# A change to a kernel

A Trainium2 kernel in raw Bass. Each change is traced through the code before it is run; then its result is given, and at the end why.

## The inputs

The reference program's inputs, by name, type and shape:

~~~text
L0_attn_x: float32 [2, 1024, 128]
L0_attn_W_q: float32 [128, 128]
L0_attn_W_k: float32 [128, 128]
L0_attn_W_v: float32 [128, 128]
L0_attn_W_o: float32 [128, 128]
L0_ffn_ln_gamma: float32 [128]
L0_ffn_ln_beta: float32 [128]
L0_ffn_fc1_q: int32 [128, 512]
L0_ffn_fc1_scales: float32 [1, 512]
L0_ffn_fc1_bias: float32 [512]
L0_ffn_fc2_q: int32 [512, 128]
L0_ffn_fc2_scales: float32 [4, 128]
L0_ffn_fc2_bias: float32 [128]
L1_attn_ln_gamma: float32 [128]
L1_attn_ln_beta: float32 [128]
L1_attn_Wq: float32 [128, 128]
L1_attn_bq: float32 [128]
L1_attn_Wk: float32 [128, 128]
L1_attn_bk: float32 [128]
L1_attn_Wv: float32 [128, 128]
L1_attn_bv: float32 [128]
L1_attn_Wo: float32 [128, 128]
L1_attn_bo: float32 [128]
L1_attn_mu: float32 [1, 1, 1, 1]
L1_ffn_w_gate: int32 [384, 128]
L1_ffn_w_up: int32 [384, 128]
L1_ffn_w_down: int32 [128, 384]
L2_attn_norm1_g: float32 [128]
L2_attn_norm1_b: float32 [128]
L2_attn_qkv_w: float32 [384, 128]
L2_attn_proj_w: float32 [128, 128]
L2_attn_proj_b: float32 [128]
L2_attn_norm2_g: float32 [128]
L2_attn_norm2_b: float32 [128]
L2_attn_fc1_w: float32 [512, 128]
L2_attn_fc1_b: float32 [512]
L2_attn_fc2_w: float32 [128, 512]
L2_attn_fc2_b: float32 [128]
L2_ffn_gate_w: float32 [16, 128]
L2_ffn_gate_bias: float32 [16]
L2_ffn_gate_proj: float32 [16, 176, 128]
L2_ffn_up_proj: float32 [16, 176, 128]
L2_ffn_down_proj: float32 [16, 128, 176]
L2_ffn_shared_gate_w: float32 [352, 128]
L2_ffn_shared_up_w: float32 [352, 128]
L2_ffn_shared_down_w: float32 [128, 352]
L3_attn_Wq: float32 [128, 128]
L3_attn_bq: float32 [128]
L3_attn_Wk: float32 [128, 128]
L3_attn_bk: float32 [128]
L3_attn_Wv: float32 [128, 128]
L3_attn_bv: float32 [128]
L3_attn_Wo: float32 [128, 128]
L3_attn_bo: float32 [128]
L3_ffn_Wr: float32 [128, 8]
L3_ffn_br: float32 [8]
L3_ffn_W1: float32 [8, 128, 512]
L3_ffn_b1: float32 [8, 512]
L3_ffn_W2: float32 [8, 512, 128]
L3_ffn_b2: float32 [8, 128]
~~~

## The kernel

This version passes the check below. Parts that the changes do not touch are left out, as marked.

~~~python
import concourse.bass as bass
from concourse import mybir
from contextlib import ExitStack
F32 = mybir.dt.float32
BF16 = mybir.dt.bfloat16
F32R = mybir.dt.float32r
I32 = mybir.dt.int32
ALU = mybir.AluOpType
ACT = mybir.ActivationFunctionType
AX = mybir.AxisListType
P = 128
D = 128
B = 2
S = 1024
TOK = B * S
NT = TOK // P
CH = 512
# ... lines 18 to 23 left out
KT = S // P
QH = S // CH
# ... lines 26 to 37 left out
E2, I2, NS2 = 16, 176, 2
R2 = 25
HID2 = E2 * I2
# ... lines 41 to 51 left out
def sandwich(nc, x, w, cols, rows, rope, fc1q, fc2q, s2row, l1int, l2fc, r2w, r2b, moe2,
             r3b, moe3a, moe3b, consts, out):
    ctx = ExitStack()
    with ctx:
        def sb(name, shape, dt=F32):
            return ctx.enter_context(nc.sbuf_tensor(name, shape, dt))
        def sem(name):
            return ctx.enter_context(nc.semaphore(name))
# ... lines 60 to 84 left out
        ident = sb("ident", [P, P])
# ... lines 86 to 96 left out
        PS = ctx.enter_context(nc.psum_tensor("PS", [P, 8 * CH], F32))
        def bank(i, a=0, b=CH):
            return PS[:, i * CH + a:i * CH + b]
        Yp = PS[:, 4 * CH:8 * CH]
# ... lines 101 to 138 left out
        wx = nc.dram_tensor("wx", (E2, TOK), F32, kind="Internal").ap()
# ... lines 140 to 145 left out
        v_own = sem("v_own")
# ... lines 147 to 208 left out
        def dve_y(dve, own, e, c):
            e.wait_y(dve, c)
            if e.add is not None:
                own.wait()
                own.link(dve.scalar_tensor_tensor(out=chunk(XH, c), in0=bank(e.y_at[c]), scalar=e.add,
                                                  in1=chunk(XH, c), op0=ALU.mult, op1=ALU.add))
            dve_stats(dve, own, STY, MVY[:, e.slot], e.y_tile, c).then_inc(y_var, 1)
# ... lines 216 to 244 left out
        def dve_edge(dve, own, e, before=lambda c: None):
            for s in range(NC + 1):
                if s < NC:
                    before(s)
                if e.norm_y and s < NC:
                    dve_y(dve, own, e, s)
# ... lines 251 to 291 left out
        def act_turned(act, e, c):
            act.wait_ge(xt_ready, e.n_x(c))
            src = bank(e.t_at[c])
            if e.split:
                act.activation(chunk(XH, c), src, ACT.Copy)
                ins = act.activation(chunk(hR, c), src, ACT.Copy)
            elif e.bias is None:
                ins = act.activation(chunk(hT, c), src, ACT.Copy)
# ... lines 300 to 315 left out
        def pe_turn_x(pe, e, c):
            pe.wait_ge(xn_ready, e.n_x(c))
            for t in tiles(c):
                ins = pe.transpose(bank(e.t_at[c], t % TPC * D, t % TPC * D + D), tile(XN, t), ident[:, :])
# ... lines 320 to 326 left out
        A = {}
# ... lines 328 to 332 left out
        sems(1, COMMON + "fill s_mm s_act mul pv ot ot_free")
# ... lines 334 to 362 left out
        def pe_values(pe, L, c, vbias):
            if vbias is not None:
                pe_bias(pe, bank(4 + c), vbias, D)
            for t in tiles(c):
                dst = PS[:, 4 * CH + t * D:4 * CH + (t + 1) * D]
# ... lines 368 to 370 left out
        def act_values(act, L, c):
# ... lines 372 to 374 left out
            act.activation(dst[:, c // QH, :, k0:k0 + TPC, :],
                           bank(4 + c).rearrange("p (k g e) -> p g k e", k=TPC, g=HG), ACT.Copy)\
# ... lines 377 to 436 left out
        def act_part0(act, L, c):
            src, dst = QKF[c % 2], qk_parts(c)
            for m in range(2):
                act.wait_ge(A[L, "qf"], 2 * c + m + 1)
                act.activation(dst[m][:, 0], src[m], ACT.Copy).then_inc(A[L, "part0"], 1)
        def act_part1(act, L, c):
            src, dst = QKF[c % 2], qk_parts(c)
            for m in range(2):
                act.wait_ge(A[L, "res"], 2 * c + m + 1)
                act.activation(dst[m][:, 1], src[m], ACT.Copy).then_inc(A[L, "part1"], 1)
# ... lines 447 to 494 left out
        def pe_turn_out(pe, L, c, at):
            for t in tiles(c):
                ins = pe.transpose(bank(at, t % TPC * D, t % TPC * D + D), tile(AT, t), ident[:, :])
# ... lines 498 to 502 left out
        def pe_y(pe, t, pairs, bias, at=4 * CH, ready=None):
            dst = PS[:, at + t * D:at + (t + 1) * D]
            if bias is not None and t % TPC == 0:
                pe_bias(pe, PS[:, at + t * D:at + t * D + CH], bias, D)
# ... lines 507 to 511 left out
        def act_attention_end(act, L, at):
            for c in (2, 3):
                act.wait_ge(A[L, "aT"], c + 1)
                act.activation(chunk(hT, c), bank(at[c - 2]), ACT.Copy).then_inc(A[L, "aTs"], 1)
# ... lines 516 to 542 left out
        def pe_max(pe, slots, m):
# ... lines 544 to 555 left out
            for x in range(2):
                r = slice(64 * x, 64 * x + ROWS)
                ins = pe.matmul(PS[:, slot(k, x):slot(k, x) + n], q[r, p, qt * P:qt * P + P],
                                key[r, p, hi * CH:hi * CH + n], start=True, stop=not diag)
            for half in range(2 if diag else 0):
                at = n - P + half * 64
                for x in range(2):
                    r = slice(64 * x, 64 * x + 64)
                    ins = pe.matmul(PS[:, slot(k, x) + at:slot(k, x) + at + 64], MASKQ[half][r, :], EYE64[r, :],
                                    start=False, stop=half == 1)
            ins.then_inc(A[0, "a_mm"], 1)
        def dve_max(dve, slots, m):
# ... lines 568 to 575 left out
            src = PS[:, slot(k, 0):slot(k, 0) + 2 * CH].rearrange("p (x n) -> p x n", x=2)[:, :, 0:max_cols(j)]
# ... lines 577 to 590 left out
        def pe_max_turn(pe, slots, g):
# ... lines 592 to 594 left out
            pe.transpose(PS[:, slot(k, 0):slot(k, 0) + CH].bitcast(BF16)[0:NROW, 0:P],
                         NB[g % 2][:, :, :].rearrange("p t n -> p (t n)"), identb[:, :]).then_inc(A[0, "a_mm"], 1)
        def dve_max_rows(dve, slots, g):
# ... lines 598 to 601 left out
            dve.tensor_copy(MT[:, :], PS[:, slot(k, 0):slot(k, 0) + CH].bitcast(BF16)[0:NROW, 0:P])\
# ... lines 603 to 640 left out
        def pe_weighted(pe, t, part):
# ... lines 642 to 655 left out
            for h in range(HG):
                ins = pe.matmul(PS[32 * h:32 * h + VC, 6 * CH + a:6 * CH + b], Vg[g % 2][:, kt, h, :],
# ... lines 658 to 660 left out
        def act_out0(act, n):
# ... lines 662 to 665 left out
            act.activation(OS[:, :], bank(6), ACT.Copy).then_inc(A[0, "o_sb"], 1)
        def pe_out0(pe, slots, n):
# ... lines 668 to 670 left out
            for i in range(TPC):
                ins = pe.transpose(PS[:, slot(k, 0) + i * P:slot(k, 0) + i * P + P], OS[:, i * P:i * P + P],
                                   ident[:, :])
            ins.then_inc(A[0, "a_mm"], 1)
        def dve_out0(dve, slots, n):
# ... lines 676 to 678 left out
            v = PS[:, slot(k, 0):slot(k, 0) + CH].rearrange("p (i h e) -> p i h e", i=TPC, h=HG)
# ... lines 680 to 705 left out
        def dve_beside_attend0(dve, own, g, s):
# ... lines 707 to 714 left out
            if g == 7 and s in (1, 2):
                dve_y(dve, own, e, s - 1)
# ... lines 717 to 843 left out
        def pe_weighted1(pe, hf, kt):
# ... lines 845 to 850 left out
            for h in range(HG):
                f = HG * kt + h
                ins = pe.matmul(PS[32 * h:32 * h + VC, 6 * CH:7 * CH], Vg[g % 2][:, kt, h, :],
                                EX[:, f * CH:f * CH + CH], start=kt == 0, stop=kt == KT - 1)
            ins.then_inc(A[1, "pv"], 1)
        def pe_out1(pe, hf):
# ... lines 857 to 859 left out
            for i in range(TPC):
                ins = pe.transpose(bank(7, i * P, i * P + P), OS[:, i * P:i * P + P], ident[:, :])
            ins.then_inc(A[1, "ot"], 1)
# ... lines 863 to 897 left out
        def dve_beside_gated(dve, own, hf):
# ... lines 899 to 902 left out
            if hf in (10, 11):
                dve_y(dve, own, edges[3], hf - 10)
# ... lines 905 to 912 left out
        def act_gated(act):
            act.wait_ge(mu_rows, 1)
            act.activation(EMU, col("mu"), ACT.Exp).then_inc(mu_rows, 1)
            for n in range(4 * NG):
                hf, qh, second = n // 2, n // 2 % 2, n % 2
                for j in range(NTILE):
# ... lines 919 to 933 left out
                    act.activation(dst, PS[:, (v % 2) * GRP * CH:((v % 2) * GRP + b - a) * CH],
# ... lines 935 to 953 left out
        def dve_gated(dve, own):
            dve.wait_ge(A[1, "part2"], 2 * NC)
            dve_quotient_begin(dve, own, 0)
            for hf in range(QH * NG):
# ... lines 958 to 971 left out
                if hf:
                    dve.wait_ge(A[1, "ot"], hf)
                dve.tensor_copy(OS[:, :], bank(6)).then_inc(A[1, "o_sb"], 1)
                dve.wait_ge(A[1, "ot"], hf + 1)
# ... lines 976 to 1034 left out
        R2W = arena(3328, E2)
        R2B = arena(3344, E2)
# ... lines 1037 to 1224 left out
        def pe_linear_turn(pe, c):
            pe.wait_ge(A[4, "o"], 2 * c + 2)
            for t in tiles(c):
                ins = pe.transpose(bank(c % 2, t % TPC * D, t % TPC * D + D), tile(XN, t), ident[:, :])
# ... lines 1229 to 1318 left out
        def act_linear(act, c):
            for i in range(3):
# ... lines 1321 to 1323 left out
                if i:
                    t = TPC * c + 2 * (i - 1)
                    act.activation(VF[:, t:t + 2, 0:D], pair_view(src, 1), ACT.Copy)
# ... lines 1327 to 1348 left out
        def act_linear_turned(act, c):
            act.wait_ge(A[4, "aT"], c + 1)
            act.activation(chunk(hT, c), bank(c % 2), ACT.Copy).then_inc(A[4, "aTs"], 1)
# ... lines 1352 to 1444 left out
        VGF = VG_ALL[:, :, :, :, :].rearrange("p a k h e -> p (a k h e)")
# ... lines 1446 to 1461 left out
        def act_lin_features(act, c, part):
# ... lines 1463 to 1474 left out
            act.activation(t1, src[:, :, 0:D], ACT.Exp)
            act.activation(t2, src[:, :, 0:D], ACT.Relu).then_inc(A[6, "exp"], 1)
            if c == 2 and part == 0:
                act.wait_ge(A[6, "kv"], 1)
            t = TPC * c % KT + 2 * part
            act.activation(VF6[:, t:t + 2, :], src[:, :, D:2 * D], ACT.Copy).then_inc(A[6, "vf"], 1)
        def dve_lin_features(dve, c, part):
            b = c % QH
            if part == 0:
                dve.wait_ge(A[6, "exp"], 3 * c + 1)
                if c == 2:
                    dve.wait_ge(A[7, "htl"], 2)
                dve.scalar_tensor_tensor(out=QF6[:, b * CH:b * CH + CH], in0=TA6[0], scalar=1.0, in1=TA6[1],
                                         op0=ALU.min, op1=ALU.add).then_inc(A[6, "feat"], 1)
            t1, t2 = [x[:, 0:256] for x in (TA6 if part else TB6)]
            at = b * CH + part * 256
            dve.wait_ge(A[6, "exp"], 3 * c + 2 + part)
            dve.scalar_tensor_tensor(out=KF6[:, at:at + 256], in0=t1, scalar=1.0, in1=t2,
                                     op0=ALU.min, op1=ALU.add).then_inc(A[6, "feat"], 1)
        def pe_lin_kv(pe, b):
            pe.wait_ge(A[6, "feat"], 6 * b + 6)
            pe.wait_ge(A[6, "vf"], 4 * b + 4)
            for k in range(KT):
                ins = pe.matmul(bank(7, 0, D), KF6[:, k * D:k * D + D], VF6[:, k, :], start=k == 0, stop=k == KT - 1)
            ins.then_inc(A[6, "kv"], 1)
        def dve_lin_kv(dve, b):
            dve.wait_ge(A[6, "kv"], b + 1)
            if b:
                dve.wait_ge(A[6, "aT"], QH * b)
            dve.tensor_tensor(KVB6, bank(7, 0, D), BLOCKM, ALU.mult).then_inc(A[6, "kvb"], 1)
        def pe_lin_out(pe, b):
            pe.wait_ge(A[6, "kvb"], b + 1)
            for c in range(QH * b, QH * b + QH):
                k = c % QH
                pe.matmul(bank(6 + k), KVB6, QF6[:, k * CH:k * CH + CH], start=True, stop=True)\
                  .then_inc(A[6, "aT"], 1)
        def pe_lin_proj(pe, b):
            for c in range(QH * b, QH * b + QH):
                pe.wait_ge(A[6, "aTs"], c + 1)
                for t in tiles(c):
                    pe_y(pe, t, [(tile(hT, t), W[:, WM["o3"], :])], RW["bo3"], at=(6 + c % QH - c) * CH)
        def act_lin_out(act, b):
            for c in range(QH * b, QH * b + QH):
                act.wait_ge(A[6, "aT"], c + 1)
                act.activation(chunk(hT, c), bank(6 + c % QH), ACT.Copy).then_inc(A[6, "aTs"], 1)
        def dve_top_k(dve, own, vals, e, k, sel, best, tmp, nt=NT):
            a, b, c = tmp
            for t in range(nt):
                ins = dve.max(best[:, t, :], vals[:, t, :])
            own.link(ins)
            kth = best[:, :, k - 1:k].broadcast_to([P, nt, e])
            dve.tensor_tensor(sel, vals, kth, ALU.is_gt)
            own.link(dve.tensor_tensor(a, vals, kth, ALU.is_equal))
            own.mark(dve.tensor_reduce(out=best[:, :, 7:8], in_=sel, axis=AX.X, op=ALU.add))
        def dve_top_k_ties(dve, own, vals, e, k, sel, best, tmp, nt=NT):
            a, b, c = tmp
            own.wait()
            own.link(dve.tensor_scalar(best[:, :, 7:8], best[:, :, 7:8], -1.0, float(k), ALU.mult, ALU.add))
            src, dst, n = a, b, 1
            while n < e:
                dve.tensor_copy(dst[:, :, 0:n], src[:, :, 0:n])
                own.link(dve.tensor_tensor(dst[:, :, n:e], src[:, :, n:e], src[:, :, 0:e - n], ALU.add))
                src, dst = dst, (c if dst is b else b)
                n *= 2
            own.link(dve.tensor_tensor(dst, src, best[:, :, 7:8].broadcast_to([P, nt, e]), ALU.is_le))
            own.link(dve.tensor_tensor(dst, dst, a, ALU.mult))
            own.link(dve.tensor_tensor(sel, sel, dst, ALU.add))
        def dve_bf16_parts(dve, own, src, dst, rest, e):
            own.link(dve.tensor_copy(dst[:, :, 0, 0:e], src))
            own.link(dve.tensor_tensor(rest, src, dst[:, :, 0, 0:e], ALU.subtract))
            own.link(dve.tensor_copy(dst[:, :, 1, 0:e], rest))
            return dve.tensor_tensor(dst[:, :, 2, 0:e], rest, dst[:, :, 1, 0:e], ALU.subtract)
        def grid(at, e):
            return work(at, NT * e).rearrange("p (t e) -> p t e", e=e)
        for n in (5, 7):
            for nm in ("lg", "sc", "sc2", "cw", "cwT", "cwTs") if n == 7 else ("lg", "sc", "cw", "cwT", "cwTs", "wx"):
                A[n, nm] = sem(f"S{n}_{nm}")
        CW5 = work(7168, NT * E2).rearrange("p (t e) -> p t e", e=E2)
        WT5 = VGF[0:E2, 0:S]
        WT7 = work(7680, CH)[0:QH * E3]
# ... lines 1555 to 1560 stand in the diff
                at = t % KT * E2
                ins = pe.matmul(bank(LG5[c // QH], at, at + E2), tile(XH, t), R2W, start=True, stop=True)
            ins.then_inc(A[5, "lg"], 1)
        def act_scores5(act, b):
            act.wait_ge(A[5, "lg"], QH * b + QH)
            act.activation(SC5[:, b * KT:b * KT + KT].rearrange("p t e -> p (t e)"),
                           bank(LG5[b], 0, KT * E2), ACT.Sigmoid).then_inc(A[5, "sc"], 1)
# ... lines 1568 to 1580 stand in the diff
            return [(e, slice(a - k * P, z - k * P)) for e, a, z in cuts if a < z]
        def sp_weights_out5(sp, b):
            sp.wait_ge(A[5, "cwTs"], b + 1)
            sp.dma_start(wx[:, b * S:b * S + S], WT5).then_inc(A[5, "wx"], 16)
            sp.wait_ge(A[5, "wx"], 16 * (b + 1))
        def sp_weights5(sp, c, r):
            n = weighted(R2 * c + r)
            slot = n % len(WB5)
            if n >= len(WB5):
                k, j = divmod(n - len(WB5), R2 - SHARED5)
                sp.wait_ge(A[5, "p"], R2 * k + SHARED5 + j + 1)
            for e, part in owners(r):
                sp.dma_start(WB5[slot][part], wx[e:e + 1, c * CH:c * CH + CH].broadcast_to([part.stop - part.start, CH]))\
                  .then_inc(w5_in[slot], 16)
        def weights_landed5(c, r):
            n = weighted(R2 * c + r)
            done = [(k, j) for k in range(NC) for j in range(SHARED5, R2)][0:n + 1]
            return n % len(WB5), 16 * sum(len(owners(j)) for m, (k, j) in enumerate(done) if m % len(WB5) == n % len(WB5))
        def dve_clear5(dve, own):
            own.mark(dve.memset(SCAN5, 1.0))
            own.wait()
            own.link(dve.memset(SCAN5[:, :, 0:1], 0.0))
        SCAN5 = work(6528, KT * E2).rearrange("p (t e) -> p t e", e=E2)
        SF5, SEL5, TMP5, U5 = [grid(5376 + 128 * i, E2)[:, 0:KT] for i in range(4)]
        G5 = [work(5888 + 32 * i, KT * 4).rearrange("p (t g) -> p t g", g=4) for i in range(6)]
        CMP5 = [work(6080 + 128 * i, KT * 16).rearrange("p (t g k) -> p t g k", g=4, k=4) for i in range(2)]
        BEST5 = work(6336, KT * 8).rearrange("p (t e) -> p t e", e=8)
        ONE5 = work(6400, KT * E2).rearrange("p (t e) -> p t e", e=E2)
        def dve_route5_a(dve, own, b):
            top1, top2, low, best, gs, gr = G5
            pair = CMP5[0].rearrange("p t g k -> p (t g k)")
            hi, lo = [pair[:, 64 * i:64 * i + 64].rearrange("p (n j) -> p n j", j=2) for i in range(2)]
            flat = [x.rearrange("p t g -> p (t g)") for x in G5]
            dve.wait_ge(A[5, "sc"], b + 1)
            own.link(dve.tensor_tensor(SF5, SC5[:, b * KT:b * KT + KT],
                                       R2B.unsqueeze(1).broadcast_to([P, KT, E2]), ALU.add))
            v = SF5.rearrange("p t (g j) -> p (t g) j", j=4)
            dve.tensor_tensor(hi, v[:, :, 0:2], v[:, :, 2:4], ALU.max)
            own.link(dve.tensor_tensor(lo, v[:, :, 0:2], v[:, :, 2:4], ALU.min))
            dve.tensor_tensor(flat[0], hi[:, :, 0], hi[:, :, 1], ALU.max)
            dve.tensor_tensor(flat[1], hi[:, :, 0], hi[:, :, 1], ALU.min)
            own.link(dve.tensor_tensor(flat[2], lo[:, :, 0], lo[:, :, 1], ALU.max))
            own.link(dve.tensor_tensor(best, top2, low, ALU.max))
            own.link(dve.tensor_tensor(gs, top1, best, ALU.add))
        def dve_route5_b(dve, own, b):
            gs, gr = G5[4], G5[5]
            other = gs.unsqueeze(2).broadcast_to([P, KT, 4, 4])
            mine = gs.unsqueeze(3).broadcast_to([P, KT, 4, 4])
            more, same = CMP5
            dve.tensor_tensor(more, other, mine, ALU.is_gt)
            own.link(dve.tensor_tensor(same, other, mine, ALU.is_equal))
            for g in range(1, 4):
                ins = dve.tensor_tensor(more[:, :, g, 0:g], more[:, :, g, 0:g], same[:, :, g, 0:g], ALU.add)
            own.link(ins)
            own.link(dve.tensor_reduce(out=gr, in_=more, axis=AX.X, op=ALU.add))
            own.link(dve.tensor_scalar(gr, gr, 1.5, None, ALU.is_lt))
            own.link(dve.tensor_tensor(TMP5.rearrange("p t (g j) -> p (t g) j", j=4),
                                       SF5.rearrange("p t (g j) -> p (t g) j", j=4),
                                       gr.rearrange("p t g -> p (t g)").unsqueeze(2).broadcast_to([P, KT * 4, 4]),
                                       ALU.mult))
            for t in range(KT):
                ins = dve.max(BEST5[:, t, :], TMP5[:, t, :])
            own.mark(ins)
        def dve_route5_c(dve, own, b):
            own.wait()
            kth = BEST5[:, :, 3:4].broadcast_to([P, KT, E2])
            dve.tensor_tensor(SEL5, TMP5, kth, ALU.is_gt)
            own.link(dve.tensor_tensor(U5, TMP5, kth, ALU.is_equal))
            dve.tensor_tensor_scan(ONE5.rearrange("p t e -> p (t e)"), SCAN5.rearrange("p t e -> p (t e)"),
                                   U5.rearrange("p t e -> p (t e)"), 0.0, ALU.mult, ALU.add)
            own.link(dve.tensor_reduce(out=BEST5[:, :, 7:8], in_=SEL5, axis=AX.X, op=ALU.add))
            own.link(dve.tensor_scalar(BEST5[:, :, 7:8], BEST5[:, :, 7:8], -1.0, 4.0, ALU.mult, ALU.add))
            own.link(dve.tensor_tensor(ONE5, ONE5, BEST5[:, :, 7:8].broadcast_to([P, KT, E2]), ALU.is_le))
            own.link(dve.tensor_tensor(U5, U5, ONE5, ALU.mult))
            own.link(dve.tensor_tensor(SEL5, SEL5, U5, ALU.add))
            own.mark(dve.tensor_tensor(SEL5, SEL5, SC5[:, b * KT:b * KT + KT], ALU.mult))
        def dve_route5_d(dve, own, b):
            own.wait()
            own.link(dve.tensor_reduce(out=BEST5[:, :, 0:1], in_=SEL5, axis=AX.X, op=ALU.add))
            own.link(dve.tensor_scalar(BEST5[:, :, 0:1], BEST5[:, :, 0:1], 1e-20, None, ALU.add))
            own.link(dve.reciprocal(BEST5[:, :, 1:2], BEST5[:, :, 0:1]))
            dve.tensor_tensor(CW5[:, b * KT:b * KT + KT], SEL5, BEST5[:, :, 1:2].broadcast_to([P, KT, E2]), ALU.mult)\
               .then_inc(A[5, "cw"], 1)
        for nm in ("htl", "w", "w_own", "gm", "um", "sg", "t", "p", "hi", "h", "dm", "ot"):
            A[5, nm] = sem(f"S5_{nm}")
        LAG5 = 3
        HL5 = [work_rounded(512 * i, 512) for i in range(LAG5)]
        HD5 = [work_rounded(1536 + 512 * i, 512) for i in range(LAG5)]
        OT5 = work(3072, TOK)
        spare = KS_ALL[:, :, :, :].rearrange("p a b n -> p (a b n)").bitcast(F32)
        PR5 = [spare[:, CH * i:CH * i + CH] for i in range(2)]
        SG5 = [spare[:, CH * (2 + i):CH * (3 + i)] for i in range(2)]
        for nm in ("htl", "w", "w_own"):
            A[7, nm] = sem(f"S7_{nm}")
        def pool_split_weights(pool, stage, n, raw, hi, rest):
            pool.tensor_copy(hi, raw).then_inc(A[stage, "w_own"], 1)
            pool.wait_ge(A[stage, "w_own"], n + 1)
            pool.tensor_tensor(rest, raw, hi.bitcast(F32), ALU.subtract).then_inc(A[stage, "w"], 1)
        RP = 5
        ORDER5 = [22, 23, 24] + list(range(22))
        SHARED5 = 3
        SPLITS5 = [("g", 4), ("u", 4), ("d", 4), ("g", 0), ("u", 0), ("d", 0), ("g", 1), ("u", 1), ("d", 1),
                   ("g", 2), ("u", 2), ("d", 2), ("g", 3), ("u", 3), ("d", 3)]
        W5 = {piece: n for n, piece in enumerate(SPLITS5)}
        def weighted(i):
            c, r = divmod(i, R2)
            return (R2 - SHARED5) * c + max(0, r - SHARED5)
        def pool_split5(pool, m, k):
            raw, hi, rest = dict(g=(MG, MGH, MGL), u=(MU, MUH, MUL), d=(MD, MDH, MDL))[m]
            at = slice(k * RP * P, (k + 1) * RP * P)
            pool_split_weights(pool, 5, W5[m, k], raw[:, at], hi[:, at], rest[:, at])
        def pe_split5(pe, c, r, names):
            k = ORDER5[r] // RP
            if c == 0 and (r == 0 or ORDER5[r - 1] // RP != k):
                pe.wait_ge(A[5, "w"], max(W5[m, k] for m in names) + 1)
        def pool_rest_of_h(pool, n, c):
            pool.wait_ge(h_ready, edges[n].n_x(c))
            pool.tensor_tensor(chunk(HTL[n], c), chunk(XH, c), chunk(hR, c).bitcast(F32), ALU.subtract)\
                .then_inc(A[n, "htl"], 1)
        def pe_parts(pe, dst, w, x, start, stop):
            pe.matmul(dst, w[0], x[0], start=start, stop=False)
            pe.matmul(dst, w[0], x[1], start=False, stop=False)
            return pe.matmul(dst, w[1], x[0], start=False, stop=stop)
        def pe_hidden_parts(pe, dst, w, x, start, stop, rest_ready, n):
            pe.matmul(dst, w[0], x[0], start=start, stop=False)
            pe.matmul(dst, w[1], x[0], start=False, stop=False)
            pe.wait_ge(rest_ready, n)
            return pe.matmul(dst, w[0], x[1], start=False, stop=stop)
        def pe_turn_y(pe, e, c, src, ready, n):
            pe.wait_ge(ready, n)
            for t in tiles(c):
                ins = pe.transpose(bank(e.y_at[c], t % TPC * D, t % TPC * D + D), tile(src, t), ident[:, :])
            ins.then_inc(y_ready, 1)
        N5 = R2 * NC
        def pe_moe5(pe):
            def down(i):
# ... lines 1717 to 1724 stand in the diff
            for i in range(N5):
                c, r = divmod(i, R2)
                x = (chunk(hR, c), chunk(HTL[5], c))
                k = slice(ORDER5[r] * P, ORDER5[r] * P + P)
                if r == 0:
                    pe.wait_ge(A[5, "htl"], c + 1)
                pe_split5(pe, c, r, "gu")
                if i >= 2:
                    pe.wait_ge(A[5, "sg"], i - 1)
                pe_parts(pe, bank(i % 2), (MGH[:, k], MGL[:, k]), x, True, True).then_inc(A[5, "gm"], 1)
                if i == 0:
                    pe.wait_ge(A[5, "sc"], 1)
                elif i >= 3:
                    pe.wait_ge(A[5, "p"], i - 2)
                pe_parts(pe, bank(2 + i % 3), (MUH[:, k], MUL[:, k]), x, True, True).then_inc(A[5, "um"], 1)
                if i >= LAG5:
                    down(i - LAG5)
                pe_beside_moe5(pe, c, r)
            for i in range(N5 - LAG5, N5):
                down(i)
        def pe_beside_moe5(pe, c, r):
            if c == 0 and r == 2:
                pe_turn_weights5(pe, 0)
            if c == 0 and r == 5:
                pe.wait_ge(A[5, "cwTs"], 1)
                pe_turn_x(pe, edges[5], 2)
            if c == 0 and r == 6:
                pe_turn_x(pe, edges[5], 3)
            if c == 0 and r == 9:
                pe.wait_ge(h_ready, edges[5].n_x(3))
                pe_logits(pe, 2)
            if c == 0 and r == 10:
                pe_logits(pe, 3)
            if c == 1 and r == 1:
                pe_turn_weights5(pe, 1)
            if c and r == (11 if c == 3 else 4):
                if c == 1:
                    pe.wait_ge(A[5, "cwTs"], 2)
                if c == 3:
                    pe.wait_ge(A[7, "lgs"], 2)
                elif c == 2:
                    pe.wait_ge(A[6, "vf"], 2)
                pe_turn_y(pe, edges[6], c - 1, OT5, A[5, "ot"], c)
            if c and r == (20 if c == 3 else 11):
                pe_turn_x(pe, edges[6], c - 1)
            if c in (1, 2) and r == 13:
                pe_lin_features(pe, c - 1, 0)
            if c in (1, 2) and r == 17:
                pe_lin_features(pe, c - 1, 1)
            if c == 2 and r == 20:
                pe_lin_kv(pe, 0)
            if c == 2 and r == 22:
                pe_lin_out(pe, 0)
            if c == 3 and r == 0:
                pe_lin_proj(pe, 0)
            if c == 3 and r == 7:
                pe_turn_x(pe, edges[7], 0)
            if c == 3 and r == 8:
                pe_turn_x(pe, edges[7], 1)
            if c == 3 and r == 9:
                pe_logits7(pe, 0)
            if c == 3 and r == 10:
                pe_logits7(pe, 1)
            if c == 3 and r == 21:
                pe_turn_weights7(pe, 0)
        def act_moe5(act):
            def upper(i):
                act.wait_ge(A[5, "p"], i + 1)
                if i >= LAG5:
                    act.wait_ge(A[5, "dm"], i - LAG5 + 1)
                act.activation(HD5[i % LAG5], PR5[i % 2], ACT.Copy).then_inc(A[5, "hi"], 1)
            def out(c):
                act.wait_ge(A[5, "dm"], R2 * c + R2)
                act.activation(chunk(OT5, c), bank(5), ACT.Copy).then_inc(A[5, "ot"], 1)
            for i in range(N5):
                c, r = divmod(i, R2)
                act.wait_ge(A[5, "gm"], i + 1)
                if i >= 2 and (i - 2) % R2 < SHARED5:
                    act.wait_ge(A[5, "p"], i - 1)
                elif i >= 2:
                    act.wait_ge(A[5, "t"], weighted(i - 1))
                act.activation(SG5[i % 2], bank(i % 2), ACT.Silu).then_inc(A[5, "sg"], 1)
                if i:
                    upper(i - 1)
                if c and r == 2:
                    out(c - 1)
                act_beside_moe5(act, c, r)
# ... lines 1812 to 1818 stand in the diff
            if c == 0 and r == 4:
                act_apply(act, edges[5], 3)
            if c == 0 and r == 7:
                act_turned(act, edges[5], 2)
            if c == 0 and r == 8:
                act_turned(act, edges[5], 3)
            if c == 0 and r == 11:
                act_scores5(act, 1)
            if c == 1 and r == 1:
                act_turn_weights5(act, 1)
            if c and r == (21 if c == 3 else 12):
                act_turned(act, edges[6], c - 1)
            if c in (1, 2) and r == 14:
                act_lin_features(act, c - 1, 0)
            if c in (1, 2) and r == 18:
                act_lin_features(act, c - 1, 1)
            if c == 2 and r == 23:
                act_lin_out(act, 0)
            if c == 3 and r == 8:
                act_turned(act, edges[7], 0)
            if c == 3 and r == 9:
                act_turned(act, edges[7], 1)
            if c == 3 and r == 13:
                act_route7(act, 0, 0)
            if c == 3 and r == 16:
                act_route7(act, 0, 1)
            if c == 3 and r == 22:
                act_turn_weights7(act, 0)
        def dve_moe5(dve, own):
            def rest(i):
                dve.wait_ge(A[5, "hi"], i + 1)
                dve.tensor_tensor(HL5[i % LAG5], PR5[i % 2], HD5[i % LAG5].bitcast(F32), ALU.subtract)\
                   .then_inc(A[5, "h"], 1)
            for i in range(N5):
                c, r = divmod(i, R2)
                dve.wait_ge(A[5, "sg"], i + 1)
                gate = SG5[i % 2]
                if r >= SHARED5:
                    slot, landed = weights_landed5(c, r)
                    gate = WB5[slot]
                    dve.wait_ge(w5_in[slot], landed)
                    dve.tensor_tensor(gate, SG5[i % 2], gate, ALU.mult).then_inc(A[5, "t"], 1)
                if i:
                    rest(i - 1)
                if r >= SHARED5:
                    dve.wait_ge(A[5, "t"], weighted(i + 1))
                if i >= 2:
                    dve.wait_ge(A[5, "h"], i - 1)
                dve.wait_ge(A[5, "um"], i + 1)
                dve.tensor_tensor(PR5[i % 2], gate, bank(2 + i % 3), ALU.mult).then_inc(A[5, "p"], 1)
                dve_beside_moe5(dve, own, c, r)
            rest(N5 - 1)
        def dve_beside_moe5(dve, own, c, r):
            if c == 0 and r == 0:
                dve_x(dve, own, edges[5], 2)
            if c == 0 and r == 1:
                dve_x(dve, own, edges[5], 3)
            if c == 0 and r == 12:
                dve_route5_a(dve, own, 1)
            if c == 0 and r == 15:
                dve_route5_b(dve, own, 1)
            if c == 0 and r == 18:
                dve_route5_c(dve, own, 1)
            if c == 0 and r == 21:
                dve_route5_d(dve, own, 1)
            if c and r == (12 if c == 3 else 5):
                dve_y(dve, own, edges[6], c - 1)
            if c and r == (14 if c == 3 else 6):
                dve_x(dve, own, edges[6], c - 1)
            if c in (1, 2) and r == 15:
                dve_lin_features(dve, c - 1, 0)
            if c in (1, 2) and r == 18:
                dve_lin_features(dve, c - 1, 1)
            if c == 2 and r == 20:
                dve_lin_kv(dve, 0)
            if c == 3 and r == 0:
                dve_y(dve, own, edges[7], 0)
            if c == 3 and r == 1:
                dve_y(dve, own, edges[7], 1)
            if c == 3 and r == 2:
# ... lines 1899 to 2006 left out
        def pe_turn_weights7(pe, b):
            pe.wait_ge(A[7, "cw"], b + 1)
            for k in range(TPC):
                ins = pe.transpose(bank(6, k * P, k * P + P)[0:QH * E3], CW7[b][:, k].rearrange("p h e -> p (h e)"),
                                   ident[:, :])
            ins.then_inc(A[7, "cwT"], 1)
        def act_turn_weights7(act, b):
# ... lines 2014 to 2016 left out
            act.activation(WT7, bank(6)[0:QH * E3], ACT.Copy).then_inc(A[7, "cwTs"], 1)
        def sp_weights_out7(sp, b):
            sp.wait_ge(A[7, "cwTs"], b + 1)
# ... lines 2020 to 2033 left out
        def pe_moe7(pe):
            pe.wait_ge(A[7, "cwTs"], 1)
            pe_turn_y(pe, edges[6], 3, OT5, A[5, "ot"], NC)
# ... lines 2037 to 2064 left out
        def pe_beside_moe7(pe, c, m):
# ... lines 2066 to 2091 left out
            if c == 2 and m == 14:
                pe.wait_ge(A[7, "cwTs"], 2)
# ... lines 2094 to 2099 left out
        def act_moe7(act):
            for i in range(N7 + 5):
# ... lines 2102 to 2107 left out
                if 1 <= i < N7 + 1:
# ... lines 2109 to 2112 left out
                    act.activation(HG7[n % RING7], GE7[n % RING7], ACT.Copy).then_inc(A[7, "hi"], 1)
# ... lines 2114 to 2144 left out
        def dve_moe7(dve, own):
            dve_y(dve, own, edges[6], 3)
# ... lines 2147 to 2182 left out
        def dve_end(dve, own, c):
            dve_y(dve, own, edges["end"], c)
            dve_x(dve, own, edges["end"], c)
            dve_shift(dve, own, c)
        def dve_beside_moe7(dve, own, c, m):
# ... lines 2188 to 2197 left out
            if c == 1 and m == 1:
                dve_y(dve, own, edges[7], 2)
                dve_y(dve, own, edges[7], 3)
# ... lines 2201 to 2215 left out
            if c == 2 and m == 16:
                dve_y(dve, own, edges["end"], 0)
# ... lines 2218 to 2220 left out
            if c == 2 and m == 20:
                dve_y(dve, own, edges["end"], 1)
# ... lines 2223 to 2225 left out
            if c == 3 and m == 16:
                dve_y(dve, own, edges["end"], 2)
# ... lines 2228 to 2233 left out
                 3: Edge(3, 2, y_ready, y_at=(7, 7, 6, 7), t_at=(7, 7, 0, 1), pool_apply=(0, 1)),
                 4: Edge(4, 3, y_ready, eps2=1, keep=True, scale=col("g2a"), bias=col("b2a")),
                 "4b": Edge("4b", None, A[4, "pj"], inner=True, scale=col("g2b"), bias=col("b2b")),
                 5: Edge(5, 4, y_ready, t_at=(0, 1, 6, 7), add=1.0, split=True),
                 6: Edge(6, 5, y_ready, y_at=(6, 6, 6, 6), t_at=(7, 7, 7, 7), pool_apply=range(NC)),
                 7: Edge(7, 6, y_ready, y_at=(6, 7, 6, 7), t_at=(6, 7, 6, 7), split=True, pool_apply=range(NC)),
                 "end": Edge("end", 7, y_ready, y_at=(6, 7, 6, 7), turn=False)}
        def turned(n):
            return edges[n].n_x(NC - 1)
        NBASE = 3
        block = ctx.enter_context(nc.Block())
        def dve_first_between(dve, own):
            e1, e2 = edges[1], edges[2]
            dve_y(dve, own, e1, 2)
            dve_y(dve, own, e1, 3)
            dve_x(dve, own, e1, 2)
            dve_x(dve, own, e1, 3)
            dve_y(dve, own, e2, 0)
            dve_y(dve, own, e2, 1)
            dve_x(dve, own, e2, 0)
            dve_x(dve, own, e2, 1)
            dve_keep(dve, own, e1, 2)
            dve_keep(dve, own, e1, 3)
            dve_y(dve, own, e2, 2)
            dve_y(dve, own, e2, 3)
            dve_x(dve, own, e2, 2)
            dve_x(dve, own, e2, 3)
            for c in range(QH):
                rest_of_part0(dve, 1, c)
            for c in range(QH):
                part2(dve, 1, c)
            for c in range(QH, NC):
                dve_part0(dve, 1, c)
                rest_of_part0(dve, 1, c)
                dve_part1(dve, 1, c)
                part2(dve, 1, c)
        def dve_between(dve, own):
            e3, e4, e4b, e5 = edges[3], edges[4], edges["4b"], edges[5]
            dve_y(dve, own, e3, 2)
            dve_y(dve, own, e3, 3)
            dve_glu(dve, 0)
            dve_x(dve, own, e3, 2)
            dve_x(dve, own, e3, 3)
            dve_glu(dve, 1)
            dve.memset(VF[:, :, D:D + 1], 1.0)
            dve_y(dve, own, e4, 0)
            dve_y(dve, own, e4, 1)
            dve_x(dve, own, e4, 0)
            dve_glu(dve, 2)
            dve_x(dve, own, e4, 1)
            dve_glu(dve, 3)
            late(dve, 1)
            dve_y(dve, own, e4, 2)
            dve_y(dve, own, e4, 3)
            dve_linear(dve, own, 0)
            dve_x(dve, own, e4, 2)
            dve_linear(dve, own, 1)
            dve_x(dve, own, e4, 3)
            dve_keep(dve, own, e4, 0)
            dve_kv_blocks(dve, 0)
            dve_keep(dve, own, e4, 1)
            dve_linear_norm(dve, own, 0)
            dve_linear_norm(dve, own, 1)
            dve_linear(dve, own, 2)
            dve_linear(dve, own, 3)
            dve_kv_blocks(dve, 1)
            dve_x(dve, own, e4b, 0)
            dve_x(dve, own, e4b, 1)
            dve_linear_norm(dve, own, 2)
            dve_linear_norm(dve, own, 3)
            dve_keep(dve, own, e4, 2)
            dve_keep(dve, own, e4, 3)
            dve_clear5(dve, own)
            dve_x(dve, own, e4b, 2)
            dve_y(dve, own, e5, 0)
            dve_x(dve, own, e4b, 3)
            dve_y(dve, own, e5, 1)
            dve_x(dve, own, e5, 0)
            dve_x(dve, own, e5, 1)
            late(dve, 2)
# ... lines 2314 to 2322 stand in the diff
                pool_y(pw, e1, first)
                pool_y(pw, e1, first + 1)
                pool_x(pw, e1, first)
                pool_x(pw, e1, first + 1)
                pool_keep(pw, first)
                pool_keep(pw, first + 1)
            for first in (0, 2):
                pool_y(pw, e2, first)
                pool_y(pw, e2, first + 1)
                pool_x(pw, e2, first)
                pool_x(pw, e2, first + 1)
        def pool_between(pool, pw):
            e3, e4, e4b, e5 = edges[3], edges[4], edges["4b"], edges[5]
            pieces = iter(SPLITS5)
            def splits(count):
                for _ in range(count):
                    pool_split5(pool, *next(pieces))
            pool_y(pw, e3, 2)
            pool_y(pw, e3, 3)
            pool_x(pw, e3, 2)
            pool_x(pw, e3, 3)
            pool_y(pw, e4, 0)
            pool_y(pw, e4, 1)
            pool_x(pw, e4, 0)
            pool_x(pw, e4, 1)
            pool_keep(pw, 0)
            pool_keep(pw, 1)
            pool_y(pw, e4, 2)
            pool_y(pw, e4, 3)
            pool_x(pw, e4, 2)
            pool_x(pw, e4, 3)
            pool_keep(pw, 2)
            pool_keep(pw, 3)
            late(pool, 2)
            splits(4)
            pool_x(pw, e4b, 0)
            pool_x(pw, e4b, 1)
            splits(5)
            pool_x(pw, e4b, 2)
            pool_y(pw, e5, 0)
            pool_x(pw, e4b, 3)
            pool_y(pw, e5, 1)
            pool_x(pw, e5, 0)
            pool_x(pw, e5, 1)
            splits(2)
            pool_rest_of_h(pool, 5, 0)
            pool_y(pw, e5, 2)
            pool_y(pw, e5, 3)
            pool.wait_ge(A[5, "cw"], 1)
            pool_x(pw, e5, 2)
            pool_x(pw, e5, 3)
            splits(4)
        @block.sync
        def _(sp):
            xv = x.rearrange("b (k p) d -> p (b k) d", p=P)
            Xv = X[:, :].rearrange("p (t d) -> p t d", d=D)
            for c in range(NC):
                k = slice(c * TPC, c * TPC + TPC)
                sp.dma_start(Xv[:, k], xv[:, k]).then_inc(x_in[c], 16)
            sp.dma_start(W[:, :, :], w).then_inc(w_in, 16)
            sp.dma_start(C[:, :], cols).then_inc(c_in, 16)
            sp.dma_start(RWS, rows).then_inc(c_in, 16)
            sp.dma_start(masks[:, :], consts.bitcast(BF16)).then_inc(c_in, 16)
            sp.dma_start(COS, rope[0]).then_inc(rope_in, 16)
            sp.dma_start(SIN, rope[1]).then_inc(rope_in, 16)
            for dst, src in ((FQ1, fc1q), (FQ2, fc2q), (FS2, s2row)):
                sp.dma_start(dst, src).then_inc(f0_in, 16)
            sp_attend0(sp)
            sp_gated(sp)
            sp_late(sp)
            outv = out.rearrange("b (k p) d -> p (b k) d", p=P)
            for c in range(NC):
                k = slice(c * TPC, c * TPC + TPC)
                sp.wait_ge(x_done, c + 1)
                sp.dma_start(outv[:, k], Xv[:, k]).then_inc(out_done, 16)
            sp.wait_ge(out_done, 16 * NC)
        @block.gpsimd
        def _(pool):
            pool.memset(ident[:, :], 0.0).then_inc(p_own, 1)
            pool.memset(identb[:, :], 0.0).then_inc(p_own, 1)
# ... lines 2403 to 2406 left out
            for m in (ident, identb):
# ... lines 2408 to 2483 left out
def layout(inputs):
# ... lines 2485 to 2528 left out
    r2w = np.concatenate([T(f["L2_ffn_gate_w"]), np.broadcast_to(f["L2_ffn_gate_bias"][None], (P, E2)),
# ... lines 2530 to 2566 left out
~~~

## The check

Each version is built for the chip and then run in the instruction-level simulator with its race detector on. The run must end, and the outputs must be finite and agree with the reference within bounds. A version can fail by a data race, a semaphore race, a deadlock, NaN or inf, wrong values, a read of memory that it has not written, or a refusal by the build. The simulator fills memory that was never written with NaN and refuses most reads of bytes that still belong to an earlier tile.

## Change 1, to the kernel above

~~~diff
--- before.py
+++ after.py
@@ -1555,6 +1555,7 @@
         CW7 = [work(7424 + KT * E3 * b, KT * E3).rearrange("p (k h e) -> p k h e", h=QH, e=E3) for b in range(B)]
         SC5 = grid(5120, E2)
         LG5 = (2, 6)
+        WT5_AT = (5, 6)
         def pe_logits(pe, c):
             pe.wait_ge(h_ready, edges[5].n_x(c))
             for t in tiles(c):
@@ -1568,13 +1569,15 @@
         def pe_turn_weights5(pe, b):
             pe.wait_ge(A[5, "cw"], b + 1)
             for k in range(KT):
-                ins = pe.transpose(PS[0:E2, 6 * CH + k * P:6 * CH + k * P + P], CW5[:, b * KT + k], ident[:, :])
+                at = WT5_AT[b] * CH + k * P
+                ins = pe.transpose(PS[0:E2, at:at + P], CW5[:, b * KT + k], ident[:, :])
             ins.then_inc(A[5, "cwT"], 1)
         def act_turn_weights5(act, b):
             act.wait_ge(A[5, "cwT"], b + 1)
             if b:
                 act.wait_ge(A[5, "wx"], 16 * b)
-            act.activation(WT5, PS[0:E2, 6 * CH:8 * CH], ACT.Copy).then_inc(A[5, "cwTs"], 1)
+            at = WT5_AT[b] * CH
+            act.activation(WT5, PS[0:E2, at:at + QH * CH], ACT.Copy).then_inc(A[5, "cwTs"], 1)
         def owners(r):
             k = ORDER5[r]
             cuts = [(e, max(k * P, e * I2), min(k * P + P, e * I2 + I2)) for e in range(E2)]
@@ -1717,8 +1720,11 @@
                 c, r = divmod(i, R2)
                 pe.wait_ge(A[5, "hi"], i + 1)
                 pe_split5(pe, c, r, "d")
-                if r == 0 and c:
-                    pe.wait_ge(A[5, "ot"], c)
+                if r == 0:
+                    if c:
+                        pe.wait_ge(A[5, "ot"], c)
+                    else:
+                        pe.wait_ge(A[5, "cwTs"], 1)
                 k = slice(ORDER5[r] * D, ORDER5[r] * D + D)
                 pe_hidden_parts(pe, bank(5), (MDH[:, k], MDL[:, k]), (HD5[i % LAG5], HL5[i % LAG5]),
                                 r == 0, r == R2 - 1, A[5, "h"], i + 1).then_inc(A[5, "dm"], 1)
@@ -1812,7 +1818,7 @@
             upper(N5 - 1)
             out(NC - 1)
         def act_beside_moe5(act, c, r):
-            if c == 0 and r == 2:
+            if c == 0 and r == 0:
                 act_turn_weights5(act, 0)
             if c == 0 and r == 3:
                 act_apply(act, edges[5], 2)
@@ -2314,9 +2320,9 @@
             dve_y(dve, own, e5, 2)
             dve_route5_a(dve, own, 0)
             dve_route5_b(dve, own, 0)
-            dve_y(dve, own, e5, 3)
             dve_route5_c(dve, own, 0)
             dve_route5_d(dve, own, 0)
+            dve_y(dve, own, e5, 3)
         def pool_first_between(pw):
             e1, e2 = edges[1], edges[2]
             for first in (0, 2):
~~~

### Trace

1. The hunks, in order.
   - `WT5_AT = (5, 6)` is a new start-bank table for the transposed weights.
   - `pe_turn_weights5` and `act_turn_weights5`: batch 0 moves from banks 6-7 to banks 5-6. Batch 1 stays on banks 6-7. In these two functions semaphores `cwT` and `cwTs` are untouched.
   - `down`: at r == 0 with c == 0 the PE now waits `cwTs >= 1`.
   - `act_beside_moe5`: the batch 0 copy moves from r == 2 to r == 0.
   - DVE code before the expert loop: `dve_y(dve, own, e5, 3)` moves from between `route5_b` and `route5_c` to after `route5_d`.

2. Shapes. KT = 1024/128 = 8 and CH = 512. For b = 0, `at = WT5_AT[b] * CH + k * P` runs from 2560 (k=0) through 3072 (k=4) to 3456 (k=7). The last write ends at 3584 = 7*512. Each 128-column output lies in one bank: k=0..3 in bank 5, k=4..7 in bank 6. For b = 1 the range is 3072 to 4096, the end of PS. The ACT read is `at:at + QH * CH`, with QH = 2, hence the same 1024 columns into `WT5`, which has S = 1024 columns on 16 partitions. Writer and reader agree. PE writing PSUM and ACT reading it are both legal.

3. Does an earlier tenant of bank 5 or 6 still have a reader when batch 0 is transposed? Edge 5 gives no `y_at`, and that default is left out. `Yp = PS[:, 4 * CH:8 * CH]` and `pe_y`'s default `at=4 * CH` put chunk c in bank 4+c. `dve_y` reads `in0=bank(e.y_at[c])` and puts the sum in `chunk(XH, c)`. Chunk 1 (bank 5) is read by `dve_y(dve, own, e5, 1)`, and chunk 2 (bank 6) by `dve_y(dve, own, e5, 2)`. Both still stand before `dve_route5_a`. The read is under `own.link`, and `route5_d` issues the `cw` increment after several further linked instructions. PE waits `A[5, "cw"] >= 1`. Both banks are closed by that wait.

4. Bank 7 is still being read by the delayed `dve_y(e5, 3)`. Who writes bank 7 next? The batch 0 transposes no longer do. The next writer is `pe_turn_x(pe, edges[5], 3)` at r == 6, since `t_at=(0, 1, 6, 7)`. It waits `xn_ready` for chunk 3, normalized data downstream of the chunk 3 sum. Thus the late read precedes that write by data dependence. Meanwhile PE writing banks 5-6, ACT reading banks 5-6 and DVE reading bank 7 touch different banks. The Trainium skill's PSUM page says that collisions arise on the same bank and quadrant, so this overlap is safe.

5. Bank 5 now has a second user, the `down` accumulator. `down(0)` is called at i = 3 (LAG5 = 3), after `pe_turn_weights5(pe, 0)` at i = 2. It waits `hi >= 1` and then the new `cwTs >= 1`, which ACT increments on the copy that reads banks 5-6. The read therefore ends before the first accumulation. `down(1)` and later follow on the same queue. At i = 25 (c=1, r=0) the old `ot` wait remains. The Trainium skill's PSUM page says the bits set by an fp32 transpose persist until a `first_mm` clears them. `down(0)` has start true at r == 0, covering all columns and partitions of bank 5, so no transposed weight is added.

6. Bank 6 after the copy: at r == 5 PE waits `cwTs >= 1` before `pe_turn_x(pe, edges[5], 2)`. Batch 1 logits at r == 9 in bank 6 wait `h_ready` for chunk 3. Batch 1 transposes at c=1, r=1 keep their former banks, and their copy keeps its slot. These are unaffected by the move of batch 0.

7. Can the earlier ACT copy deadlock? At i = 0 ACT waits `gm >= 1`, issues Silu, which increments `sg` to 1, and then blocks on `cwT >= 1`. PE must reach i = 2 without further ACT work.
   - i=0: `htl >= 1` comes from `pool_rest_of_h(pool, 5, 0)`, ahead of Pool's `cw` wait. `w` needs max(0,1)+1 = 2, and Pool has issued 4+5+2 splits. `sc >= 1` was needed by the batch 0 routing already.
   - i=1: bank 1 and bank 3, no `sg` or `p` wait.
   - i=2: `wait_ge(sg, i - 1)` is `sg >= 1`, already made. No `p` wait applies, since that starts at i >= 3, and no `down` runs.
   
   PE then waits `cw`, which DVE makes before its expert loop and without any ACT increment from iteration 1. `cwT` arrives and ACT goes on. At i = 3 PE needs `sg >= 2` and `p >= 1`, both supplied once ACT resumes. No cycle closes.

8. Does the DVE move form a cycle with Pool? Pool does `pool_y(pw, e5, 2)`, `pool_y(pw, e5, 3)`, then `pool.wait_ge(A[5, "cw"], 1)`. Suppose `pool_y` for chunk 3 waits for its variance: DVE increments `cw` first and `y_var` next, neither waiting for Pool in the routing lines. Then DVE at i = 0 needs `sg >= 1` and `um >= 1`, and in `dve_x(e5, 2)` whatever Pool or ACT gives for chunk 2. Pool has by then passed both waits. The bodies of `pool_y` and `dve_x` are left out. ACT's own printed position cannot block this, since step 7 frees it without DVE's loop.

9. Does removing `dve_y` from between `b` and `c` lose a DVE ordering? `route5_b` ends with `own.mark(ins)` on the maxima, and `route5_c` starts with `own.wait()` before reading BEST5. `route5_c` ends with a mark on SEL5, and `route5_d` starts with a wait. The intervening stage was not the wait. The moved `dve_y` starts with its own `own.wait()`, and `y_var` increments keep the order chunk 2, chunk 3.

10. `cw` no longer implies that chunk 3 was summed. Does another buffer lean on that? The `WT5` write follows `cwT`, issued on PE after its earlier matmuls. The skill's TensorE page says matmuls complete in program order, so the PE side is still implied. CW5 at work(7168) and ONE5 are written a little earlier relative to chunk 3. The work map's earlier users are left out, and no printed line shows chunk 3 of edge 5 using them: its sum uses bank 7 and XH.

11. `WT5` and `wx`: the SP store waits `cwTs >= 1` and batch 1's copy waits `wx >= 16`. ACT alone increments `cwTs`, in batch order, so the new PE threshold of 1 has one meaning.

12. Weighing: no printed path gives an unordered access, a cycle or a stale add. The riskiest new access is the batch 0 transpose and copy in bank 5, beside the accumulator. It is closed on one side by `cw` after `dve_y(e5, 1)` and on the other by `pe.wait_ge(A[5, "cwTs"], 1)` in `down(0)`. The remaining doubt is in the omitted buffer map and edge helpers. The forecast is a pass.

Verdict before the run: it passes the check (chance of passing: 88 in 100).

### Result

The version passed the check. It also gave the right result on a Trainium2 chip.

## Why change 1 passed

A near version failed with a data race:

~~~text
PsumBankConflict: PSUM bank conflict (core 0): PE WRITE(PS) and the earlier DVE READ(PS) both use PSUM bank 7, partitions 0-31, and nothing orders them: the earlier instruction is DVE instruction #1210 and engine PE is only synchronized with DVE instructions through #1209.
[cut]
~~~

From that version to this one:

~~~diff
--- before.py
+++ after.py
@@ -1556,4 +1556,5 @@
         SC5 = grid(5120, E2)
         LG5 = (2, 6)
+        WT5_AT = (5, 6)
         def pe_logits(pe, c):
             pe.wait_ge(h_ready, edges[5].n_x(c))
@@ -1569,5 +1570,6 @@
             pe.wait_ge(A[5, "cw"], b + 1)
             for k in range(KT):
-                ins = pe.transpose(PS[0:E2, 6 * CH + k * P:6 * CH + k * P + P], CW5[:, b * KT + k], ident[:, :])
+                at = WT5_AT[b] * CH + k * P
+                ins = pe.transpose(PS[0:E2, at:at + P], CW5[:, b * KT + k], ident[:, :])
             ins.then_inc(A[5, "cwT"], 1)
         def act_turn_weights5(act, b):
@@ -1575,5 +1577,6 @@
             if b:
                 act.wait_ge(A[5, "wx"], 16 * b)
-            act.activation(WT5, PS[0:E2, 6 * CH:8 * CH], ACT.Copy).then_inc(A[5, "cwTs"], 1)
+            at = WT5_AT[b] * CH
+            act.activation(WT5, PS[0:E2, at:at + QH * CH], ACT.Copy).then_inc(A[5, "cwTs"], 1)
         def owners(r):
             k = ORDER5[r]
@@ -1718,6 +1721,9 @@
                 pe.wait_ge(A[5, "hi"], i + 1)
                 pe_split5(pe, c, r, "d")
-                if r == 0 and c:
-                    pe.wait_ge(A[5, "ot"], c)
+                if r == 0:
+                    if c:
+                        pe.wait_ge(A[5, "ot"], c)
+                    else:
+                        pe.wait_ge(A[5, "cwTs"], 1)
                 k = slice(ORDER5[r] * D, ORDER5[r] * D + D)
                 pe_hidden_parts(pe, bank(5), (MDH[:, k], MDL[:, k]), (HD5[i % LAG5], HL5[i % LAG5]),
~~~

The change moves `dve_y(dve, own, e5, 3)` behind `dve_route5_d(dve, own, 0)`, which increments `A[5, "cw"]`. The wait `pe.wait_ge(A[5, "cw"], b + 1)` therefore no longer covers that read of bank 7, the default edge-5 place of chunk 3, inferred from `Yp` and `pe_y`.

The near version still put the batch 0 transposes at `6 * CH + k * P`, so k=4 to 7 wrote bank 7. Its message names a PE write and DVE read #1210 in bank 7, with PE synchronized only through #1209. Likely #1209 is the routing instruction that increments `cw`, and #1210 is the moved `dve_y` read.

`WT5_AT = (5, 6)` with `at = WT5_AT[b] * CH + k * P` puts batch 0 in banks 5 and 6. Their readers, `dve_y` of chunks 1 and 2, still precede the `cw` increment. The ACT copy reads the same 1024 columns.

Bank 5 is also the `down` accumulator. `pe.wait_ge(A[5, "cwTs"], 1)` holds `down(0)` until ACT has copied. The `hi` wait printed before it is already met only by an ACT instruction queued behind that copy, because `upper(0)` is issued at i = 1 and the copy at i = 0. The new wait may therefore be spare, and no run without it is shown.

The deciding rule, from the message, is that two engines may use one PSUM bank and the same partitions only if something orders them. The PSUM page says the same per bank and quadrant.

The trace in hindsight. Steps 3 to 5 decided it: `cw` covers the readers of banks 5 and 6, bank 7 is left to the late read, and `cwTs` guards the accumulator.

Step 9 is false in "starts with its own `own.wait()`". `dve_y` begins with `e.wait_y(dve, c)`; `own.wait()` comes next, because edge 5 has `add=1.0`.

Step 3 inferred the default `y_at`, and the message's bank 7 fits that. Step 8 left the bodies of `pool_y` and `dve_x` open, and step 10 the buffer map. The pass settles both as far as the check goes, and the separate chip result was right.

To carry over. When a PSUM read is moved behind the semaphore increment that used to cover it, list every bank the waiting engine writes next. If the write is moved to other banks instead, check the earlier readers and the next accumulator of those banks.
